# A change to a kernel

A Trainium2 kernel in raw Bass. Each change is traced through the code before it is run; then its result is given, and at the end why.

## The inputs

From the reference program:

~~~python
kernel_name = 'mk_cond_seq_d4_seqx_r4_9128f4'
~~~

The reference program's inputs, by name, type and shape:

~~~text
x: float32 [64, 64, 256]
cond_1024: float32 [64, 256]
fside_BxSx3_0: float32 [64, 64, 3]
L0_cond_W_mod: float32 [256, 1536]
L0_cond_b_mod: float32 [1536]
L0_cond_W_qkv: float32 [256, 3072]
L0_cond_W_out: float32 [1024, 256]
L0_cond_b_out: float32 [256]
L0_cond_W1: float32 [256, 1024]
L0_cond_b1: float32 [1024]
L0_cond_W2: float32 [1024, 256]
L0_cond_b2: float32 [256]
L1_cond_norm1_w: float32 [256]
L1_cond_qkv_w: float32 [768, 256]
L1_cond_q_norm_w: float32 [16]
L1_cond_k_norm_w: float32 [16]
L1_cond_proj_w: float32 [256, 256]
L1_cond_proj_b: float32 [256]
L1_cond_norm2_w: float32 [256]
L1_cond_w1: float32 [682, 256]
L1_cond_w3: float32 [682, 256]
L1_cond_w2: float32 [256, 682]
L1_cond_ada_w: float32 [1536, 256]
L1_cond_ada_b: float32 [1536]
L2_cond_in_proj_w: float32 [768, 256]
L2_cond_in_proj_b: float32 [768]
L2_cond_out_w: float32 [256, 256]
L2_cond_out_b: float32 [256]
L2_cond_mlp_w1: float32 [1024, 256]
L2_cond_mlp_b1: float32 [1024]
L2_cond_mlp_w2: float32 [256, 1024]
L2_cond_mlp_b2: float32 [256]
L2_cond_film_w: float32 [1536, 256]
L2_cond_film_b: float32 [1536]
L2_cond_tg_fc_w: float32 [1024, 256]
L2_cond_tg_fc_b: float32 [1024]
L2_cond_tg_out_w: float32 [256, 512]
L2_cond_tg_out_b: float32 [256]
L3_cond_ln_g: float32 [256]
L3_cond_ln_b: float32 [256]
L3_cond_W1: float32 [256, 256]
L3_cond_b1: float32 [256]
L3_cond_W2: float32 [256, 8192]
L3_cond_b2: float32 [8192]
~~~

## The kernel

This version passes the check below. Parts that the changes do not touch are left out, as marked.

~~~python
import numpy as np
import concourse.bass as bass
from concourse import mybir
from contextlib import ExitStack
F32 = mybir.dt.float32
F32R = mybir.dt.float32r
ACT = mybir.ActivationFunctionType
ALU = mybir.AluOpType
AXX = mybir.AxisListType.X
LN_EXP = "natural_log_exp_and_others"
P = 128
B, T, D = 64, 64, 256
N = B * T
DH = D // P
CH = 512
NCH = N // CH
CB = CH // T
# ... lines 18 to 30 left out
class Count:
    def __init__(self, handle):
        self.h, self.base = handle, CREDIT
    def at(self, n):
        return n + self.base
    def passed(self, n):
        self.base += n
def cond_stack_kernel(nc, io):
    ctx = ExitStack()
    with ctx:
# ... lines 41 to 50 left out
        MOD = [sb(f"MOD{l}", [P, 6, DH, B]) for l in range(3)]
# ... lines 52 to 63 left out
        f_xs, f_xh, f_xl, f_mean, f_d, f_dd, f_ss, f_sqh, f_sql, f_var, f_v, f_ln, f_rs = [
            count(n) for n in ("f_xs", "f_xh", "f_xl", "f_mean", "f_d", "f_dd", "f_ss", "f_sqh", "f_sql", "f_var", "f_v", "f_ln", "f_rs")]
        f_n1, f_n2, f_n3, f_n, f_m, f_h, f_hh, f_hl, h_done = [
            count(n) for n in ("f_n1", "f_n2", "f_n3", "f_n", "f_m", "f_h", "f_hh", "f_hl", "h_done")]
# ... lines 68 to 73 left out
        q_sb, ka_sb, kd_sb, va_sb, vd_sb = [count(n) for n in ("q_sb", "ka_sb", "kd_sb", "va_sb", "vd_sb")]
# ... lines 75 to 101 left out
        with ExitStack() as sc:
# ... lines 103 to 125 left out
            with nc.Block() as block:
                small = [(cT[:], io["condT"].rearrange("(k p) b -> p k b", p=P)), (bm[:], io["b_mods"]), (n12[:], io["norm_w"]),
                         (ident[:], io["ident"]), (hmask[:], io["hmask"]), (pos[:], io["pos"]),
                         (ada[:], io["cond"]), (bias_cols[:], io["bias_cols"]), (tgb[:], io["tg_b"]),
                         (gB[:], io["ln_gb"].rearrange("(o a) d -> o a d", o=1).to_broadcast([B, 2, D])),
                         (b1[:], io["l3_b1"]), (b2c[:], io["l3_b2c"]),
                         (b2r[:], io["l3_b2r"].rearrange("(o a) n -> o a n", o=1).to_broadcast([B, 2, D * RANK])),
# ... lines 133 to 228 left out
                def _(dve):
# ... lines 230 to 233 left out
                    step(nc.vector.tensor_reduce(st[:, 0:1], ada[:], AXX, ALU.add))
# ... lines 235 to 237 left out
                    step(nc.vector.tensor_reduce(st[:, 1:2], ada[:], AXX, ALU.add))
                    nc.vector.tensor_scalar(st[:, 2:3], st[:, 1:2], 1.0 / D, 1e-5, ALU.mult, ALU.add).then_inc(s_max.h, 1)
# ... lines 240 to 242 left out
                    step(nc.vector.tensor_scalar(an2[:], an, float(np.float32(1 / (2 * np.pi))), 12582912.0, ALU.mult, ALU.add))
                    step(nc.vector.tensor_scalar(an2[:], an2[:], 12582912.0, None, ALU.subtract))
                    for part in io["two_pi"]:
                        step(nc.vector.scalar_tensor_tensor(out=an.rearrange("p t a -> p (t a)"), in0=an2[:].rearrange("p t a -> p (t a)"),
                                                            scalar=-part, in1=an.rearrange("p t a -> p (t a)"), op0=ALU.mult, op1=ALU.add))
# ... lines 248 to 251 left out
                    nc.vector.tensor_scalar(an3[:], an3[:], -1.0, float(np.float32(np.pi / 2)), ALU.mult, ALU.add).then_inc(qk_n.h, 1)
                    for l in range(3):
                        for h in range(2):
                            u = l * 2 + h
                            dve.wait_ge(q_ps.h, q_ps.at(u + 1))
                            nc.vector.tensor_tensor(
                                MOD[l][:, 3 * h:3 * h + 3].rearrange("p a k b -> p (a k) b"),
                                bk[u % 2][:, 0:6 * B].rearrange("p (m b) -> p m b", b=B),
                                bm[:, l, 6 * h:6 * h + 6].unsqueeze(2).to_broadcast([P, 6, B]), ALU.add).then_inc(k_ps.h, 1)
                            dve.wait_ge(k_ps.h, k_ps.at(u + 1))
                            i = SC_A if h == 0 else SC_M
                            if l == 1:
                                for k in range(DH):
                                    step(nc.vector.tensor_scalar(MOD[l][:, i, k], MOD[l][:, i, k], 1.0, n12[:, h, k:k + 1], ALU.add, ALU.mult))
                            else:
                                step(nc.vector.tensor_scalar(MOD[l][:, i], MOD[l][:, i], 1.0, None, ALU.add))
# ... lines 268 to 270 left out
                    nc.vector.tensor_tensor(ada2[:], ada[:], gB[:, 1], ALU.add).then_inc(s_sub.h, 1)
                    for q in range(2):
                        for h in range(DH):
                            u = q * 2 + h
                            dve.wait_ge(a_ps.h, a_ps.at(u + 1))
                            nc.vector.tensor_tensor(
                                As[:, q, h].rearrange("p b r -> p r b"), BK[u % 2][:].rearrange("p (r b) -> p r b", b=B),
                                b2c[:, q, h].unsqueeze(2).to_broadcast([P, RANK, B]), ALU.add).then_inc(g_act.h, 1)
                    for q in range(2):
                        for n in range(4):
                            u = q * 4 + n
                            dve.wait_ge(s_ready.h, s_ready.at(u + 1))
                            nc.vector.tensor_tensor(Bs[:, q, n * 512:(n + 1) * 512], S2[0:B, u % 2, :],
                                                    b2r[:, q, n * 512:(n + 1) * 512], ALU.add).then_inc(g_hi.h, 1)
                    step_v.pending = step.n[0]
            d_in.passed(16 * n_small); w_in.passed(96); w_hi.passed(64); w_lo.passed(64)
            q_ps.passed(6); t4_ps.passed(1); o_ps.passed(1); a_ps.passed(4); s_ready.passed(8)
            q_sb.passed(1); p_exp.passed(1); step_a.passed(4); pt_sb.passed(1); o_sb.passed(1)
            step_v.passed(step_v.pending); ka_sb.passed(1); s_max.passed(1); qk_n.passed(1); k_ps.passed(6)
            s_sub.passed(1); g_act.passed(4); g_hi.passed(8); out_dma.passed(64)
        def tok(c):
            return bass.ds(c * CH, CH)
        def load_split(sp_list, scope):
# ... lines 294 to 309 left out
            def passed():
                w_st[0].passed(16 * ((n + 1) // 2)); w_st[1].passed(16 * (n // 2)); w_hi.passed(n); w_lo.passed(n)
            return sync, scalar, vector, n, passed
        class Front:
            def __init__(self, scope, l, i_sh, i_sc, centred, eps, mean_bank, var_bank, free_mean, free_var, h_free, keep_h=True, preload=False):
                tag = f"{nc.next_id()}"
                self.preload = preload
                self.l, self.i_sh, self.i_sc, self.centred, self.eps = l, i_sh, i_sc, centred, eps
                self.mean_bank, self.var_bank, self.free_mean, self.free_var, self.h_free = mean_bank, var_bank, free_mean, free_var, h_free
# ... lines 319 to 322 left out
                self.Tm = sb("Tm" + tag, [P, DH, CH], F32, scope)
                self.V1, self.V2, self.V3 = [sb(f"V{i}" + tag, [P, CH], F32, scope) for i in range(3)]
                self.H32 = [sb(f"H32_{i}" + tag, [P, DH, CH], F32, scope) for i in range(2 if keep_h else 1)]
                self.HH = [sb(f"HH_{i}" + tag, [P, DH, CH], F32R, scope) for i in range(2)]
                self.HL = [sb(f"HL_{i}" + tag, [P, DH, CH], F32R, scope) for i in range(2)]
            def h32(self, p):
                return self.H32[p % len(self.H32)]
            def _by_batch(self, i):
                return MOD[self.l][:, i]
# ... lines 332 to 335 left out
            def act_square(self, act, c):
                act.wait_ge(f_h.h, f_h.at(c))
                if self.centred:
                    act.wait_ge(f_d.h, f_d.at(c + 1))
                nc.scalar.activation(self.Tm[:], self.Dv[:] if self.centred else X[:, :, tok(c)], ACT.Square).then_inc(f_dd.h, 1)
# ... lines 341 to 344 left out
            def act_rstd(self, act, c):
                if self.preload:
                    nc.scalar.preload_act_table_set(LN_EXP)
                act.wait_ge(f_v.h, f_v.at(c + 1))
                nc.scalar.activation(self.V2[:], self.V1[:], ACT.Ln).then_inc(f_ln.h, 1)
                act.wait_ge(f_ln.h, f_ln.at(c + 1))
# ... lines 351 to 356 stand in the diff
                nc.gpsimd.tensor_tensor(self.XS[:], X[:, 0, tok(c)], X[:, 1, tok(c)], ALU.add).then_inc(f_xs.h, 1)
            def pool_xl(self, pool, c):
                pool.wait_ge(f_xh.h, f_xh.at(c + 1))
                nc.gpsimd.tensor_tensor(self.FB[:], self.XS[:], self.FA[:].bitcast(F32), ALU.subtract).then_inc(f_xl.h, 1)
            def pool_ss(self, pool, c):
                pool.wait_ge(f_dd.h, f_dd.at(c + 1))
                if not self.centred:
                    pool.wait_ge(f_sql.h, f_sql.at(c))
                nc.gpsimd.tensor_tensor(self.XS[:], self.Tm[:, 0], self.Tm[:, 1], ALU.add).then_inc(f_ss.h, 1)
# ... lines 366 to 378 stand in the diff
            def pe_mean(self, pe, c):
                if self.centred:
                    pe.wait_ge(f_xl.h, f_xl.at(c + 1))
                    self.free_mean(pe, c)
                    self._sum(self.mean_bank).then_inc(f_mean.h, 1)
            def pe_var(self, pe, c):
                pe.wait_ge(f_sql.h, f_sql.at(c + 1))
                self.free_var(pe, c)
                self._sum(self.var_bank).then_inc(f_var.h, 1)
# ... lines 388 to 394 stand in the diff
                dve.wait_ge(f_var.h, f_var.at(c + 1))
                nc.vector.tensor_scalar(self.V1[:], self.var_bank, self.eps, None, ALU.add).then_inc(f_v.h, 1)
            def dve_norm(self, dve, c):
                dve.wait_ge(f_rs.h, f_rs.at(c + 1))
                nc.vector.scalar_tensor_tensor(out=self.V3[:], in0=self.V2[:], scalar=-0.5, in1=self.V2[:], op0=ALU.mult, op1=ALU.mult).then_inc(f_n1.h, 1)
                dve.wait_ge(f_n1.h, f_n1.at(c + 1))
                nc.vector.tensor_tensor(self.V3[:], self.V3[:], self.V1[:], ALU.mult).then_inc(f_n2.h, 1)
                dve.wait_ge(f_n2.h, f_n2.at(c + 1))
                nc.vector.scalar_tensor_tensor(out=self.V3[:], in0=self.V3[:], scalar=1.5, in1=self.V2[:], op0=ALU.add, op1=ALU.mult).then_inc(f_n3.h, 1)
                dve.wait_ge(f_n3.h, f_n3.at(c + 1))
                r = self.V3[:].unsqueeze(1).to_broadcast([P, DH, CH])
# ... lines 406 to 422 stand in the diff
            def act_all(self, act, c, p, early=False):
                if self.centred:
                    self.act_xh(act, c)
                self.act_square(act, c)
                self.act_sqh(act, c)
                if not early:
                    self.act_rstd(act, c)
                    self.act_hh(act, c, p)
            def pool_all(self, pool, c, early=False):
                if self.centred:
                    self.pool_xs(pool, c)
                    self.pool_xl(pool, c)
# ... lines 435 to 455 stand in the diff
                body(2 * j + 1, 1, 2)
            body(NCH - 2, 0, 1)
            body(NCH - 1, 1, 0)
        def split3(out, w_hi_ap, w_lo_ap, x_hi, x_lo, first, last):
            nc.tensor.matmul(out, w_lo_ap, x_hi, start=first, stop=False)
# ... lines 461 to 466 left out
        def residual_half(c, l, m, i_g, bcol, RT, bank):
            nc.vector.scalar_tensor_tensor(
                out=RT[:, m].rearrange("p (b t) -> p b t", t=T), in0=bank[:, m].rearrange("p (b t) -> p b t", t=T),
                scalar=bias_cols[:, bcol + m:bcol + m + 1],
                in1=MOD[l][:, i_g, m, bass.ds(c * CB, CB)].unsqueeze(2).to_broadcast([P, CB, T]),
                op0=ALU.add, op1=ALU.mult).then_inc(out_taken.h, 1)
        def residual_pool(pool, c, RT):
            pool.wait_ge(out_taken.h, out_taken.at(2 * c + 2))
            nc.gpsimd.tensor_tensor(spare[:, 0:1], RT[:, 0, 0:1], RT[:, 1, 0:1], ALU.add).then_inc(spare_done.h, 1)
            pool.wait_ge(spare_done.h, spare_done.at(1))
            nc.gpsimd.tensor_tensor(X[:, :, tok(c)], X[:, :, tok(c)], RT[:], ALU.add).then_inc(x_added.h, 1)
        def attention0():
            with ExitStack() as sc:
# ... lines 480 to 487 left out
                KB = [sb(f"KB0_{i}", [P, CB, 2, T], scope=sc) for i in range(2)]
                VB = [sb(f"VB0_{i}", [P, CB, 2, 2, DH0], scope=sc) for i in range(2)]
# ... lines 490 to 500 left out
                def pe_proj(pe, G, jj, c, p, first):
                    if jj == 0:
                        pe.wait_ge(f_hl.h, f_hl.at(c + 1))
# ... lines 504 to 520 left out
                def pe_v(pe, G, jj, c, p):
                    for hf in range(2):
# ... lines 523 to 526 left out
                        for b in range(CB // 2):
                            for k in range(DH):
                                for h2 in range(2):
                                    bb = hf * CB // 2 + b
                                    last = nc.tensor.matmul(BK[hf][h2 * T:(h2 + 1) * T, b * P:(b + 1) * P],
                                                            fr.h32(p)[:, k, bb * T:(bb + 1) * T], WV[:, k, h2, jj:jj + 2, :],
# ... lines 533 to 555 left out
                def dve_v(dve, jj, c):
                    if jj % 2 == 0:
                        gr = c * 4 + jj // 2
                        for hf in range(2):
                            dve.wait_ge(v_ps.h, v_ps.at(2 * gr + hf + 1))
                            if not (isinstance(gr, int) and gr < 2):
# ... lines 562 to 568 stand in the diff
                    def body(c, p, more):
                        for j in range(2, PAIRS):
                            step(c, j, p, more)
                        for j in range(2):
                            step(c + 1, j, 1 - p, more, tail=True)
# ... lines 574 to 577 left out
                with nc.Block() as block:
# ... lines 579 to 584 left out
                    def _(pe):
                        for c in range(2):
# ... lines 587 to 590 left out
                            fr.pe_var(pe, c)
# ... lines 592 to 595 left out
                        def step(c, j, p, more, tail=False, first=False):
# ... lines 597 to 649 left out
                            if more == 2 and not first:
                                if j == M_MEAN:
                                    fr.pe_mean(pe, c + 2)
                                if j == M_VAR:
                                    fr.pe_var(pe, c + 1)
# ... lines 655 to 658 left out
                    def _(act):
# ... lines 660 to 666 left out
                        def step(c, j, p, more, tail=False, first=False):
# ... lines 668 to 685 left out
                            if more and not tail and not first and j == M_NORM:
                                fr.act_rstd(act, c + 1)
                            if more and not tail and j == M_HH:
                                fr.act_hh(act, c + 1, 1 - p)
# ... lines 690 to 700 left out
                    def _(dve):
                        fr.dve_all(dve, 0, 0)
                        fr.dve_all(dve, 1, 1, early=True)
                        fr.dve_v(dve, 1)
# ... lines 705 to 707 left out
                        dve_v(dve, 0, 0)
                        def step(c, j, p, more, tail=False, first=False):
                            g = c * PAIRS + j
                            if more or not tail:
# ... lines 712 to 716 left out
                                nc.vector.tensor_tensor(SP[j % 2][:].rearrange("p t a k -> p (t a) k"), sv,
                                                        mx[:, j % 2].unsqueeze(2).to_broadcast([P, TL * 2, T]), ALU.subtract).then_inc(s_sub.h, 1)
                            weights = (more or not tail or j == 0) and not (first and j == 0)
                            if weights:
                                i = (j + 1) % 2
                                dve.wait_ge(p_exp.h, p_exp.at(g))
                                nc.vector.tensor_reduce(sm[:, i], SP[i][:].rearrange("p t a k -> p (t a) k"), AXX, ALU.add).then_inc(p_sum.h, 1)
                                dve.wait_ge(p_sum.h, p_sum.at(g))
                                nc.vector.reciprocal(rs[:, i], sm[:, i]).then_inc(p_rec.h, 1)
# ... lines 726 to 733 stand in the diff
                                dve_proj(dve, g + 1, jn, cn)
                            if weights:
                                dve.wait_ge(o_ps.h, o_ps.at(g))
                                dve.wait_ge(p_rec.h, p_rec.at(g))
                                dve.wait_ge(ot_ps.h, ot_ps.at(g - 1))
                                nc.vector.tensor_tensor(OT[:], O.rearrange("p (a d) -> p a d", d=DH0),
                                                        rs[:, i].unsqueeze(2).to_broadcast([P, TL * 2, DH0]), ALU.mult).then_inc(o_sb.h, 1)
                            if ahead:
                                dve_v(dve, jn, cn)
                            if more and not tail and not first and j == M_NORM:
                                fr.dve_norm(dve, c + 1)
                            if more and not tail and j == M_HL:
                                fr.dve_hl(dve, c + 1, 1 - p)
                            if more == 2 and not first:
                                if not tail and j == M_D - 1:
                                    fr.dve_d(dve, c + 2)
                                if tail and j == M_VAR:
                                    fr.dve_v(dve, c + 1)
# ... lines 752 to 758 left out
                    def _(pool):
                        for i in range(2):
                            nc.gpsimd.memset(KB[i][:], 0.0).then_inc(step_p.h, 1)
                            nc.gpsimd.memset(VB[i][:], 0.0).then_inc(step_p.h, 1)
                        fr.pool_all(pool, 0)
                        fr.pool_all(pool, 1, early=True)
                        def body(c, p, more):
# ... lines 766 to 772 stand in the diff
                                fr.pool_sql(pool, c + 2)
                            residual_pool(pool, c, RT)
                        chunks(pool, body)
                fr.passed(); l_passed(); d_in.passed(16); step_p.passed(4)
                n = NCH * PAIRS
                for c in (q_ps, k_ps, q_sb, ka_sb, kd_sb, s_ready, s_max, s_sub, p_exp, p_sum, p_rec, pt_ps, pt_sb, o_ps, o_sb,
                          ot_ps, ot_hi, ot_lo, out_ready, v_ps, va_sb, vd_sb):
                    c.passed(n)
                out_taken.passed(2 * NCH); x_added.passed(NCH)
        def feed_forward(tag, l, kind, n_m, ins1, in2, centred, eps, bcol_in, bcol_out):
            with ExitStack() as sc:
# ... lines 784 to 787 left out
                h_free = lambda e, c: None if isinstance(c, int) and c < 2 else e.wait_ge(a_ps.h, a_ps.at(n_m * (c - 1)))
                MB, VBK = S2[:, 0, :], S2[:, 1, :]
                fr = Front(sc, l, SH_M, SC_M, centred, eps, MB, VBK,
                           lambda pe, c: pe.wait_ge(f_d.h, f_d.at(c)), lambda pe, c: pe.wait_ge(f_v.h, f_v.at(c)), h_free, keep_h=False, preload=True)
# ... lines 792 to 808 left out
                def h_x(eng, c, p):
                    if eng is nc.scalar:
                        if not (isinstance(c, int) and c < 2):
                            h_free(eng, c)
                        nc.scalar.activation(fr.HH[p][:], X[:, :, tok(c)], ACT.Copy).then_inc(f_hh.h, 1)
                    else:
# ... lines 815 to 824 stand in the diff
                    @block.sync
                    def _(sp):
                        l_sync(sp)
                    @block.tensor
                    def _(pe):
                        def up(G, m, c, p, first):
                            if m == 0:
                                pe.wait_ge(f_hl.h, f_hl.at(c + 1))
# ... lines 833 to 841 left out
                        if not gate:
                            for c in range(2):
                                fr.pe_mean(pe, c)
                                fr.pe_var(pe, c)
                        pe.wait_ge(w_lo.h, w_lo.at(n_w))
                        up(0, 0, 0, 0, True)
                        def body(c, p, more):
                            for m in range(n_m):
# ... lines 850 to 863 left out
                                if more == 2 and not gate and m == M_SQL:
                                    fr.pe_var(pe, c + 2)
                        chunks(pe, body)
                    @block.scalar
                    def _(act):
# ... lines 869 to 874 left out
                        def body(c, p, more):
                            for m in range(n_m):
# ... lines 877 to 893 left out
                                if more and m == M_RSTD:
                                    fr.act_rstd(act, c + 1)
                                if more and m == M_HH:
                                    fr.act_hh(act, c + 1, 1 - p)
# ... lines 898 to 906 left out
                    def _(dve):
# ... lines 908 to 913 left out
                        def body(c, p, more):
                            for m in range(n_m):
                                g = c * n_m + m
                                gf = Gf[m % 2][:]
                                if not gate and more and m == M_VAR:
                                    fr.dve_v(dve, c + 1)
# ... lines 920 to 933 left out
                                dve.wait_ge(g_hi.h, g_hi.at(g + 1))
                                nc.vector.tensor_tensor(Gl[m % 2][:], gf, Gh[m % 2][:].bitcast(F32), ALU.subtract).then_inc(g_lo.h, 1)
                                if gate:
                                    if more and m == 0:
                                        h_x(dve, c + 1, 1 - p)
# ... lines 939 to 946 stand in the diff
                                    fr.dve_d(dve, c + 2)
                            dve.wait_ge(g_used.h, g_used.at((c + 1) * n_m))
                            if gate:
                                for mo in range(DH):
                                    nc.vector.scalar_tensor_tensor(out=X[:, mo, tok(c)], in0=O2[:, mo, :], scalar=bias_cols[:, bcol_out + mo:bcol_out + mo + 1],
                                                                   in1=X[:, mo, tok(c)], op0=ALU.add, op1=ALU.add).then_inc(out_taken.h, 1)
# ... lines 953 to 956 left out
                    def _(pool):
                        if not gate:
                            fr.pool_all(pool, 0)
                            fr.pool_all(pool, 1, early=True)
                        def body(c, p, more):
# ... lines 962 to 968 stand in the diff
                                fr.pool_ss(pool, c + 2)
                                fr.pool_sql(pool, c + 2)
                            residual_pool(pool, c, RT)
                        if not gate:
                            chunks(pool, body)
                if gate:
                    f_hh.passed(NCH); f_hl.passed(NCH)
                else:
                    fr.passed(); x_added.passed(NCH)
                l_passed()
                n = NCH * n_m
                for c in (a_ps, g_hi, g_lo, g_used):
                    c.passed(n)
                g_act.passed(2 * n if gate else n)
                if kind != "gelu":
                    g_mul.passed(n)
                out_taken.passed(2 * NCH)
        def attention12(l):
            with ExitStack() as sc:
# ... lines 988 to 1021 left out
                def pe_proj(pe, tt, t, c, p, first):
                    if t == 0:
                        pe.wait_ge(f_hl.h, f_hl.at(c + 1))
# ... lines 1025 to 1031 left out
                def pe_v(pe, tt, t, c, p, first):
                    if not first:
                        pe.wait_ge(va_sb.h, va_sb.at(tt)); pe.wait_ge(vd_sb.h, vd_sb.at(tt))
                    for b in range(2):
                        for k in range(DH):
                            for h2 in range(2):
                                last = nc.tensor.matmul(VBK[h2 * T:(h2 + 1) * T, b * P:(b + 1) * P],
                                                        fr.h32(p)[:, k, t * P + b * T:t * P + (b + 1) * T], WV[:, k, h2],
# ... lines 1040 to 1060 left out
                def dve_v(dve, tt, t):
                    dve.wait_ge(v_ps.h, v_ps.at(tt + 1))
                    if not (isinstance(tt, int) and tt < 2):
                        dve.wait_ge(o_ps.h, o_ps.at(tt - 3))
                    if l == 2:
                        for half in range(2):
                            nc.vector.tensor_tensor(VB[t][half * T:(half + 1) * T, :, :, half, 0:DH1], v_src(half),
                                                    VBI[half * T:(half + 1) * T].unsqueeze(1).to_broadcast([T, 2, PAIRS, DH1]),
                                                    ALU.add).then_inc((va_sb, vd_sb)[half].h, 1)
                    else:
                        nc.vector.tensor_copy(VB[t][T:P, :, :, 1, 0:DH1], v_src(1)).then_inc(vd_sb.h, 1)
                def dve_sum(dve, tt):
                    if l == 1:
                        dve.wait_ge(sq_sb.h, sq_sb.at(tt + 1))
                        nc.vector.tensor_reduce(SS[:, 0], SQ[:], AXX, ALU.add).then_inc(ss_sum.h, 1)
                        dve.wait_ge(ss_sum.h, ss_sum.at(tt + 1))
                        nc.vector.tensor_scalar(SS[:, 0], SS[:, 0], 1.0 / DH1, 1e-6, ALU.mult, ALU.add).then_inc(ss_eps.h, 1)
                def dve_qk(dve, tt, t):
                    qk = QKB[:].rearrange("p (h d) -> p h d", d=DH1)
                    if l == 1:
# ... lines 1081 to 1085 left out
                        nc.vector.scalar_tensor_tensor(out=SS[:, 3], in0=SS[:, 2], scalar=1.5, in1=SS[:, 1], op0=ALU.add, op1=ALU.mult).then_inc(ss_r.h, 1)
# ... lines 1087 to 1091 left out
                    if l == 1:
                        nc.vector.tensor_tensor(QN[t % 2][:], qk, SS[:, 3].unsqueeze(2).to_broadcast([P, 2 * H, DH1]), ALU.mult).then_inc(qk_n.h, 1)
                    else:
                        nc.vector.tensor_tensor(QN[t % 2][:], qk, WN[:], ALU.add).then_inc(qk_n.h, 1)
                def pool_rope(pool, tt, t):
                    pool.wait_ge(qk_n.h, qk_n.at(tt + 1))
                    q = QN[t % 2]
                    if l == 1:
# ... lines 1100 to 1102 left out
                        cs = rope_c1[:, bass.ds(tt, 1), :].to_broadcast([P, 2 * H, n])
                        sn = rope_s1[:, bass.ds(tt, 1), :].rearrange("p o (a i) -> p o a i", i=2)
                        qv = q[:, :, 0:n].rearrange("p h (a i) -> p h a i", i=2)
                        bv = RB[:, :, 0:n].rearrange("p h (a i) -> p h a i", i=2)
                        halves = [(bv[:, :, :, i], qv[:, :, :, 1 - i], sn[:, :, :, i].to_broadcast([P, 2 * H, n // 2])) for i in range(2)]
                    else:
                        n = DH1
                        cs = RC[:, 0:1, :].to_broadcast([P, 2 * H, n])
                        halves = [(RB[:, :, 8 * i:8 * i + 8], q[:, :, 8 - 8 * i:16 - 8 * i], RC[:, 1:2, 8 * i:8 * i + 8].to_broadcast([P, 2 * H, 8]))
# ... lines 1112 to 1118 left out
                    nc.gpsimd.tensor_tensor(q[:, :, 0:n], RA[:, :, 0:n], RB[:, :, 0:n], ALU.add).then_inc(rc.h, 1)
# ... lines 1120 to 1128 left out
                with nc.Block() as block:
                    @block.sync
                    def _(sp):
                        sp.dma_start(WV[:], io[f"l{l}_wv"].rearrange("(k p) (a n) -> p k a n", p=P, a=2)).then_inc(d_in.h, 16)
                        sp.dma_start(WN[:], io[f"l{l}_qkrow"].rearrange("(o h) d -> o h d", o=1).to_broadcast([P, 2 * H, DH1])).then_inc(d_in.h, 16)
                        if l == 2:
                            for half in range(2):
                                sp.dma_start(VBI[half * T:(half + 1) * T], io["l2_vrow"][half:half + 1].to_broadcast([T, PAIRS, DH1])).then_inc(d_in.h, 16)
# ... lines 1137 to 1140 left out
                    def _(pe):
                        for c in range(2):
                            fr.pe_mean(pe, c)
                            fr.pe_var(pe, c)
# ... lines 1145 to 1198 left out
                        def step(c, t, p, more, tail=False, first=False):
# ... lines 1200 to 1202 left out
                            if more or not tail:
                                pe.wait_ge(q_sb.h, q_sb.at(tt + 1))
                                pe.wait_ge(kd_sb.h, kd_sb.at(2 * tt + 2))
                                pe.wait_ge(s_sub.h, s_sub.at(tt))
                                for g in range(2):
                                    for b in range(2):
                                        last = nc.tensor.matmul(SB_[b * T:(b + 1) * T, g, :], QT[t % 2][:, g, b * T:(b + 1) * T],
                                                                KB[t % 2][:, g, b].rearrange("p h k -> p (h k)"), start=True, stop=True)
# ... lines 1211 to 1216 stand in the diff
                            if ahead(t, more, tail, 1):
                                qk_t(pe, tt + 1, (t + 1) % TL)
                            if t != 1 and not first:
                                out_t(pe, tt - 2, (t - 2) % TL, 2)
                            if ahead(t, more, tail, 2):
                                pe_v(pe, tt + 2, (t + 2) % TL, c + (t + 2) // TL, (p + (t + 2) // TL) % 2, False)
                            if not first:
# ... lines 1224 to 1231 stand in the diff
                                    pe.wait_ge(f_v.h, f_v.at(c + more))
                                project(1, 0)
                                out_t(pe, tt - 1, prev, 1)
                        for t in range(2):
                            pe_proj(pe, t, t, 0, 0, t == 0)
# ... lines 1237 to 1241 left out
                    def _(act):
# ... lines 1243 to 1257 left out
                        def step(c, t, p, more, tail=False, first=False):
                            tt = c * TL + t
                            prev = (t - 1) % TL
                            if ahead(t, more, tail, 2):
                                act_square(act, tt + 2)
                                act_root(act, tt + 2)
                            if not first:
                                for i, bank in enumerate((TR_PA, TR_PB)):
# ... lines 1266 to 1271 stand in the diff
                                fr.act_sqh(act, c + 2)
                            if ahead(t, more, tail, 1):
                                q_t(tt + 1, (t + 1) % TL)
                            if t != 1 and not first:
                                oh(tt - 2, (t - 2) % TL, c)
# ... lines 1277 to 1292 stand in the diff
                            act_root(act, t)
                        q_t(0, 0)
                        fr.act_rstd(act, 1)
                        step(0, 0, 0, 2, first=True)
                        chunks(act, steps(step, lambda c, more: None))
                    @block.vector
                    def _(dve):
                        fr.dve_all(dve, 0, 0)
                        fr.dve_all(dve, 1, 1, early=True)
                        fr.dve_v(dve, 1)
# ... lines 1303 to 1305 left out
                        def spread_k(tt, t):
                            dve.wait_ge(q_sb.h, q_sb.at(tt + 1))
                            dve.wait_ge(s_ready.h, s_ready.at(tt - 1))
                            for g in range(2):
                                src = TR_T4[:, (2 + g) * P:(3 + g) * P].rearrange("p (b k) -> p b k", b=2)
                                nc.vector.tensor_tensor(KB[t % 2][:, g], src.unsqueeze(2).to_broadcast([P, 2, 8, T]),
                                                        hmask[:].unsqueeze(1).unsqueeze(3).to_broadcast([P, 2, 8, T]), ALU.mult).then_inc(kd_sb.h, 1)
# ... lines 1313 to 1316 left out
                        def step(c, t, p, more, tail=False, first=False):
# ... lines 1318 to 1323 left out
                                sv = SB_[:].rearrange("p g (h k) -> p (g h) k", k=T)
                                nc.vector.tensor_reduce(mx[:, t % 2], sv, AXX, ALU.max).then_inc(s_max.h, 1)
                            if ahead(t, more, tail, 2):
                                dve_qk(dve, tt + 2, (t + 2) % TL)
                            if more or not tail:
# ... lines 1329 to 1336 stand in the diff
                                ol(tt - 2, (t - 2) % TL)
                            if more and t == 1:
# ... lines 1339 to 1346 stand in the diff
                                dve.wait_ge(o_ps.h, o_ps.at(tt))
                                ov = O.rearrange("p (h d) -> p h d", d=DH1 + 1)
                                nc.vector.reciprocal(rs[:], ov[:, :, DH1]).then_inc(p_rec.h, 1)
                                dve.wait_ge(p_rec.h, p_rec.at(tt))
                                dve.wait_ge(ot_ps.h, ot_ps.at(tt - 1))
# ... lines 1352 to 1359 stand in the diff
                                dve.wait_ge(out_ready.h, out_ready.at(2 * c + i + 1))
                                residual_half(c, l, m, G_A, BC[f"b_out{l}"], RT, O2)
                        for t in range(2):
                            dve_sum(dve, t)
                            dve_v(dve, t, t)
# ... lines 1365 to 1367 left out
                        fr.dve_norm(dve, 1)
                        chunks(dve, steps(step, residual))
                    @block.gpsimd
                    def _(pool):
# ... lines 1372 to 1383 left out
                        def step(c, t, p, more, tail=False, first=False):
# ... lines 1385 to 1388 left out
                                fr.pool_ss(pool, c + 2)
                            if ahead(t, more, tail, 2):
                                pool_rope(pool, tt + 2, (t + 2) % TL)
                            if more == 2 and t == 1 and l == 2:
                                fr.pool_xl(pool, c + 2)
# ... lines 1394 to 1400 stand in the diff
                for c in (q_ps, v_ps, t4_ps, q_sb, va_sb, vd_sb, qk_n, rc, ra, s_ready, s_max, s_sub, p_exp, p_rec, o_ps, o_sb, ot_ps, ot_hi, ot_lo):
                    c.passed(NT)
                for c in (kd_sb, pt_ps, pt_sb, rb):
                    c.passed(2 * NT)
                if l == 1:
                    for c in (qk_w, sq_sb, ss_sum, ss_eps, ss_ln, ss_exp, ss_n1, ss_n2, ss_r):
                        c.passed(NT)
                out_ready.passed(2 * NCH); out_taken.passed(2 * NCH); x_added.passed(NCH)
        def low_rank():
            with ExitStack() as sc:
# ... lines 1411 to 1418 left out
                def mask(c):
                    return bmask[:, CB * (c % 2):CB * (c % 2) + CB].unsqueeze(2).to_broadcast([P, CB, T])
                with nc.Block() as block:
                    @block.sync
                    def _(sp):
# ... lines 1424 to 1429 left out
                        for c in range(NCH):
                            sp.wait_ge(x_added.h, x_added.at(2 * c + 2))
                            sp.dma_start(outT[:, :, c * CH:(c + 1) * CH], XO[c % 2][:]).then_inc(out_st[c % 2].h, 16)
                        sp.wait_ge(out_st[0].h, out_st[0].at(8 * NCH))
                        sp.wait_ge(out_st[1].h, out_st[1].at(8 * NCH))
                    @block.tensor
                    def _(pe):
                        pe.wait_ge(d_in.h, d_in.at(80))
                        for c in range(NCH):
# ... lines 1439 to 1460 left out
                    def _(act):
                        for c in range(NCH):
# ... lines 1463 to 1468 left out
                    def _(dve):
                        dve.wait_ge(d_in.h, d_in.at(80))
                        for c in range(NCH):
# ... lines 1472 to 1480 left out
                            for m in range(DH):
                                dve.wait_ge(o_ps.h, o_ps.at(2 * c + m + 1))
                                nc.vector.tensor_tensor(XO[c % 2][:, m], O2[:, m, :], X[:, m, c * CH:(c + 1) * CH], ALU.add).then_inc(x_added.h, 1)
# ... lines 1484 to 1556 left out
~~~

## The check

Each version is built for the chip and then run in the instruction-level simulator with its race detector on. The run must end, and the outputs must be finite and agree with the reference within bounds. A version can fail by a data race, a semaphore race, a deadlock, NaN or inf, wrong values, a read of memory that it has not written, or a refusal by the build. The simulator fills memory that was never written with NaN and refuses most reads of bytes that still belong to an earlier tile.

## Change 1, to the kernel above

~~~diff
--- before.py
+++ after.py
@@ -351,6 +351,7 @@
                 nc.scalar.activation(self.V2[:], self.V2[:], ACT.Exp, scale=-0.5).then_inc(f_rs.h, 1)
             def act_hh(self, act, c, p):
                 act.wait_ge(f_h.h, f_h.at(c + 1))
+                act.wait_ge(f_hl.h, f_hl.at(c))
                 nc.scalar.activation(self.HH[p][:], self.h32(p)[:], ACT.Copy).then_inc(f_hh.h, 1)
             def pool_xs(self, pool, c):
                 pool.wait_ge(f_sql.h, f_sql.at(c))
@@ -366,13 +367,20 @@
             def pool_sql(self, pool, c):
                 pool.wait_ge(f_sqh.h, f_sqh.at(c + 1))
                 nc.gpsimd.tensor_tensor(self.FB[:], self.XS[:], self.FA[:].bitcast(F32), ALU.subtract).then_inc(f_sql.h, 1)
-            def pool_scale(self, pool, c):
+            def pool_h(self, pool, c, p):
                 pool.wait_ge(f_n.h, f_n.at(c + 1))
-                pool.wait_ge(f_sql.h, f_sql.at(c + 1))
                 for k in range(DH):
                     m = MOD[self.l][:, self.i_sc, k, bass.ds(c * CB, CB)].unsqueeze(2).to_broadcast([P, CB, T])
                     nc.gpsimd.tensor_tensor(self.Tm[:, k].rearrange("p (b t) -> p b t", t=T),
                                             self.Dv[:, k].rearrange("p (b t) -> p b t", t=T), m, ALU.mult).then_inc(f_m.h, 1)
+                pool.wait_ge(f_m.h, f_m.at(2 * c + 2))
+                self.h_free(pool, c)
+                h = self.h32(p)
+                for k in range(DH):
+                    m = MOD[self.l][:, self.i_sh, k, bass.ds(c * CB, CB)].unsqueeze(2).to_broadcast([P, CB, T])
+                    last = nc.gpsimd.tensor_tensor(h[:, k].rearrange("p (b t) -> p b t", t=T),
+                                                   self.Tm[:, k].rearrange("p (b t) -> p b t", t=T), m, ALU.add)
+                last.then_inc(f_h.h, 1)
             def _sum(self, bank):
                 nc.tensor.matmul(bank, mean_w[:], self.FB[:], start=True, stop=False)
                 return nc.tensor.matmul(bank, mean_w[:], self.FA[:], start=False, stop=True)
@@ -388,7 +396,7 @@
             def dve_d(self, dve, c):
                 if self.centred:
                     dve.wait_ge(f_mean.h, f_mean.at(c + 1))
-                    dve.wait_ge(f_m.h, f_m.at(2 * c))
+                    dve.wait_ge(f_h.h, f_h.at(c))
                     nc.vector.tensor_tensor(self.Dv[:], X[:, :, tok(c)], self.mean_bank.unsqueeze(1).to_broadcast([P, DH, CH]),
                                             ALU.subtract).then_inc(f_d.h, 1)
             def dve_v(self, dve, c):
@@ -406,17 +414,8 @@
                 if self.centred:
                     nc.vector.tensor_tensor(self.Dv[:], self.Dv[:], r, ALU.mult).then_inc(f_n.h, 1)
                 else:
-                    dve.wait_ge(f_m.h, f_m.at(2 * c))
+                    dve.wait_ge(f_h.h, f_h.at(c))
                     nc.vector.tensor_tensor(self.Dv[:], X[:, :, tok(c)], r, ALU.mult).then_inc(f_n.h, 1)
-            def dve_h(self, dve, c, p):
-                dve.wait_ge(f_m.h, f_m.at(2 * c + 2))
-                self.h_free(dve, c)
-                h = self.h32(p)
-                for k in range(DH):
-                    m = MOD[self.l][:, self.i_sh, k, bass.ds(c * CB, CB)].unsqueeze(2).to_broadcast([P, CB, T])
-                    last = nc.vector.tensor_tensor(h[:, k].rearrange("p (b t) -> p b t", t=T),
-                                                   self.Tm[:, k].rearrange("p (b t) -> p b t", t=T), m, ALU.add)
-                last.then_inc(f_h.h, 1)
             def dve_hl(self, dve, c, p):
                 dve.wait_ge(f_hh.h, f_hh.at(c + 1))
                 nc.vector.tensor_tensor(self.HL[p][:], self.h32(p)[:], self.HH[p][:].bitcast(F32), ALU.subtract).then_inc(f_hl.h, 1)
@@ -435,21 +434,20 @@
                 self.pool_ss(pool, c)
                 self.pool_sql(pool, c)
                 if not early:
-                    self.pool_scale(pool, c)
+                    self.pool_h(pool, c, 0)
             def dve_all(self, dve, c, p, early=False):
                 self.dve_d(dve, c)
                 if not early:
                     self.dve_v(dve, c)
                     self.dve_norm(dve, c)
-                    self.dve_h(dve, c, p)
                     self.dve_hl(dve, c, p)
             def passed(self):
                 if self.centred:
                     for c in (f_xs, f_xh, f_xl, f_mean, f_d):
                         c.passed(NCH)
+                f_m.passed(2 * NCH)
                 for c in (f_dd, f_ss, f_sqh, f_sql, f_var, f_v, f_ln, f_rs, f_n1, f_n2, f_n3, f_n, f_h, f_hh, f_hl):
                     c.passed(NCH)
-                f_m.passed(2 * NCH)
         def chunks(eng, body):
             with eng.Fori(0, NCH // 2 - 1) as j:
                 body(2 * j, 0, 2)
@@ -562,7 +560,7 @@
                                 dve.wait_ge(o_ps.h, o_ps.at(2 * gr - 2))
                             nc.vector.tensor_copy(VB[(jj // 2) % 2][T:P, 4 * hf:4 * hf + 4, :, 1, :],
                                                   BK[hf][T:P, :].rearrange("p (b r d) -> p b r d", b=4, r=2)).then_inc(vd_sb.h, 1)
-                M_NORM, M_H, M_HH, M_HL = 2, 4, 4, 5
+                M_NORM, M_HH, M_HL = 2, 4, 5
                 M_XH, M_MEAN, M_D, M_SQ, M_SQH = 3, 4, 5, 5, 6
                 M_SQL, M_VAR = 7, 1
                 def steps(step, residual):
@@ -726,8 +724,6 @@
                             if not first:
                                 dve.wait_ge(ot_hi.h, ot_hi.at(g - 1))
                                 nc.vector.tensor_tensor(OL[:], TRB[:], OH[:].bitcast(F32), ALU.subtract).then_inc(ot_lo.h, 1)
-                            if more and not tail and j == M_H:
-                                fr.dve_h(dve, c + 1, 1 - p)
                             ahead = (not tail and (more or j < PAIRS - 1)) or (tail and more)
                             if ahead:
                                 cn, jn, pn = nxt(c, j, p)
@@ -766,7 +762,7 @@
                             if more == 2:
                                 fr.pool_xs(pool, c + 2)
                             if more:
-                                fr.pool_scale(pool, c + 1)
+                                fr.pool_h(pool, c + 1, 1 - p)
                             if more == 2:
                                 fr.pool_xl(pool, c + 2)
                                 fr.pool_ss(pool, c + 2)
@@ -815,10 +811,10 @@
                         eng.wait_ge(f_hh.h, f_hh.at(c + 1))
                         nc.vector.tensor_tensor(fr.HL[p][:], X[:, :, tok(c)], fr.HH[p][:].bitcast(F32), ALU.subtract).then_inc(f_hl.h, 1)
                 if centred:
-                    M_VAR, M_RSTD, M_NORM, M_H, M_HH, M_HL = 0, 0, 1, 3, 3, 4
+                    M_VAR, M_RSTD, M_NORM, M_HH, M_HL = 0, 0, 1, 4, 4
                     M_XH, M_MEAN, M_D, M_SQ, M_SQH, M_SQL = 1, 3, 4, 5, 6, 7
                 else:
-                    M_VAR, M_RSTD, M_NORM, M_H, M_HH, M_HL = 0, 0, 1, 2, 3, 3
+                    M_VAR, M_RSTD, M_NORM, M_HH, M_HL = 0, 0, 1, 3, 3
                     M_SQ, M_SQH, M_SQL = 3, 4, 5
                 dual = n_in == 2
                 with nc.Block() as block:
@@ -939,8 +935,6 @@
                                     continue
                                 if more and m == M_NORM:
                                     fr.dve_norm(dve, c + 1)
-                                if more and m == M_H:
-                                    fr.dve_h(dve, c + 1, 1 - p)
                                 if more and m == M_HL:
                                     fr.dve_hl(dve, c + 1, 1 - p)
                                 if more == 2 and centred and m == M_D:
@@ -962,7 +956,7 @@
                             if more == 2 and centred:
                                 fr.pool_xs(pool, c + 2)
                             if more:
-                                fr.pool_scale(pool, c + 1)
+                                fr.pool_h(pool, c + 1, 1 - p)
                             if more == 2:
                                 if centred:
                                     fr.pool_xl(pool, c + 2)
@@ -1211,6 +1205,8 @@
                                 last.then_inc(s_ready.h, 1)
                             if more == 2 and t == 2:
                                 fr.pe_mean(pe, c + 2)
+                            if more == 2 and tail:
+                                fr.pe_var(pe, c + 1)
                             prev = (t - 1) % TL
                             if not first:
                                 weights_t(pe, tt - 1, prev, more or not tail)
@@ -1224,8 +1220,6 @@
                                 if t == 1:
                                     pe.wait_ge(out_taken.h, out_taken.at(2 * c))
                                 weigh(pe, tt - 1, prev)
-                            if more == 2 and t == 3:
-                                fr.pe_var(pe, c + 2)
                             if tail:
                                 pe.wait_ge(ot_hi.h, ot_hi.at(tt - 2)); pe.wait_ge(ot_lo.h, ot_lo.at(tt - 2))
                                 if more:
@@ -1266,6 +1260,8 @@
                                     act.wait_ge(pt_ps.h, pt_ps.at(2 * tt - 1 + i))
                                     act.wait_ge(o_ps.h, o_ps.at(tt - 1))
                                     nc.scalar.activation(PT[:, 4 * i:4 * i + 4].rearrange("p r q -> p (r q)"), bank[:], ACT.Copy).then_inc(pt_sb.h, 1)
+                            if more and t == 1:
+                                fr.act_hh(act, c + 1, 1 - p)
                             if more == 2 and t == 1 and l == 2:
                                 fr.act_xh(act, c + 2)
                             if more == 2 and t == 3:
@@ -1277,16 +1273,14 @@
                             if more or not tail:
                                 act.wait_ge(s_sub.h, s_sub.at(tt + 1))
                                 nc.scalar.activation(SP[t % 2][:], SP[t % 2][:], ACT.Exp, scale=DH1 ** -0.5).then_inc(p_exp.h, 1)
-                            if more and t == 1:
-                                fr.act_hh(act, c + 1, 1 - p)
                             if ahead(t, more, tail, 2):
                                 act_v(act, tt + 2, (t + 2) % TL)
                             if tail:
                                 oh(tt - 1, prev, c)
                             if more == 2 and t == 2:
                                 fr.act_square(act, c + 2)
-                            if more == 2 and t == 3:
-                                fr.act_rstd(act, c + 2)
+                            if more == 2 and tail:
+                                fr.act_rstd(act, c + 1)
                         for t in range(2):
                             act_square(act, t)
                             act_v(act, t, t)
@@ -1329,8 +1323,8 @@
                                 dve.wait_ge(s_max.h, s_max.at(tt + 1))
                                 dve.wait_ge(pt_ps.h, pt_ps.at(2 * tt - 2))
                                 nc.vector.tensor_tensor(SP[t % 2][:], sv, mx[:, t % 2].unsqueeze(2).to_broadcast([P, H, T]), ALU.subtract).then_inc(s_sub.h, 1)
-                            if more and t == 1:
-                                fr.dve_h(dve, c + 1, 1 - p)
+                            if more == 2 and tail:
+                                fr.dve_v(dve, c + 1)
                             if ahead(t, more, tail, 1):
                                 spread_k(tt + 1, (t + 1) % TL)
                             if t != 1 and not first:
@@ -1339,8 +1333,6 @@
                                 fr.dve_hl(dve, c + 1, 1 - p)
                             if more == 2 and t == 2:
                                 fr.dve_d(dve, c + 2)
-                            if more == 2 and tail:
-                                fr.dve_norm(dve, c + 1)
                             if ahead(t, more, tail, 2):
                                 dve_v(dve, tt + 2, (t + 2) % TL)
                             if not first:
@@ -1352,8 +1344,8 @@
                                 nc.vector.tensor_tensor(OT[:], ov[:, :, 0:DH1], rs[:].unsqueeze(2).to_broadcast([P, H, DH1]), ALU.mult).then_inc(o_sb.h, 1)
                             if tail:
                                 ol(tt - 1, prev)
-                            if more == 2 and t == 3:
-                                fr.dve_v(dve, c + 2)
+                            if more == 2 and tail:
+                                fr.dve_norm(dve, c + 1)
                         def residual(c, more):
                             dve.wait_ge(x_added.h, x_added.at(c))
                             for i, m in enumerate((1, 0)):
@@ -1394,7 +1386,7 @@
                             if more == 2 and t == 3:
                                 fr.pool_sql(pool, c + 2)
                             if more == 2 and t == 0:
-                                fr.pool_scale(pool, c + 1)
+                                fr.pool_h(pool, c + 1, p if tail else 1)
                         step(0, 0, 0, 2, first=True)
                         chunks(pool, steps(step, lambda c, more: residual_pool(pool, c, RT)))
                 fr.passed(); l_passed(); d_in.passed(n_d); step_p.passed(2 * TL); step_a.passed(TL)
~~~

### Trace

1. Hunks, in order.
   - `act_hh`: new wait on `f_hl.at(c)`.
   - `pool_scale` becomes `pool_h(c, p)`: scale `Dv` into `Tm`, wait `f_m`, call `h_free(pool, c)`, write `h32(p)`, increment `f_h`. The wait on `f_sql` goes.
   - `dve_d` and the uncentred norm wait on `f_h.at(c)` in place of `f_m.at(2 * c)`.
   - `dve_h` is removed. `pool_all` calls `pool_h(pool, c, 0)`, `dve_all` drops its call, and the `f_m` count moves within `passed`.
   - attention0: `M_H` and the DVE call go, and Pool calls `pool_h(pool, c + 1, 1 - p)`.
   - feed_forward: new constants, the DVE call goes, and Pool calls `pool_h(pool, c + 1, 1 - p)`.
   - attention12: `pe_var` moves from t == 3 (c + 2) to tail (c + 1). `act_hh` moves earlier in t == 1. `act_rstd` and `dve_v` move to tail, and `dve_norm` goes to the end of tail. Pool calls `pool_h(pool, c + 1, p if tail else 1)`.

2. Operands of `pool_h`. `Tm`, `Dv`, `MOD` and `H32` are all made by `sb(...)`, so they are in SBUF. GpSimd has no PSUM port, and none is used. Each Q7 core serves its own 16 partitions; the add reads the same partitions that the multiply wrote, and `pool.wait_ge(f_m.h, f_m.at(2 * c + 2))` also stands between them. Legal.

3. Does dropping the `f_sql` wait expose `Tm`? `pool_ss(c)` reads `Tm` on Pool. `f_n` for chunk c follows `f_rs`, `f_ln`, `f_v`, `f_var`, and `pe_var` waits `f_sql.at(c + 1)`. So `f_n.at(c + 1)` implies it. On the other side `act_square(c)` waits `f_h.at(c)`, now raised after the add has read `Tm`. Both directions hold.

4. Is `Dv` safe? `dve_d(c)` waits `f_h.at(c)`. Chunk c-1's multiply reads `Dv` before its add, and the add is what raises `f_h`. This is a later point than `f_m.at(2 * c)`, so the cover is stronger.

5. feed_forward uses `keep_h=False`, one H32. Can Pool write chunk 1 while DVE or ACT still reads chunk 0? Pool needs `f_n.at(2)`, raised by `dve_norm(1)` in body 0 at m = 1. `dve_hl(0)` stood before it on the strict-FIFO DVE queue, and it had waited for `f_hh.at(1)`. In a middle trip, `pool_h(c + 1)` needs norm(c + 1), issued after `dve_hl(c)` of body c-1. The single buffer is free each time. `h_free` for chunk 2 is `a_ps.at(n_m)`, chunk 0's matmuls, which precede chunk 1's, so no cycle appears.

6. The new wait in `act_hh`: chunk 0 waits `f_hl.at(0)`, satisfied at once. Chunk c + 1 waits for `dve_hl(c)`, issued one chunk earlier. The last, chunk NCH-1 = 7, waits `f_hl.at(7)`, raised by chunk 6. No deadlock.

7. Constants in feed_forward. Centred: ACT does `act_hh` at m = 4, DVE does `dve_hl` at 4 then `dve_d(c + 2)` at 4, and the square is at 5. `dve_d` waits `f_h.at(c + 2)`, raised by `pool_h(c + 1)`, which needs only norm(c + 1) from m = 1. Uncentred: `act_hh` and `dve_hl` at 3 on their own queues. No circular wait.

8. attention12 tail ordering. Take the tail step for chunk 1, more = 2. PE runs `pe_var(2)` after the score matmuls, needing `f_sql.at(3)` from Pool's t == 3. DVE then does `dve_v(2)` and ACT does `act_rstd(2)` after `oh`. DVE's `ol` precedes `dve_norm(2)`. PE waits `f_v.at(c + more)` = `f_v.at(3)` before `project(1, 0)`, and `dve_v(2)` gives exactly that. `pool_h(2)` waits `f_n.at(3)` from the end of that DVE step. `act_hh(2)` at t == 1 of chunk 1 waits `f_h.at(3)`. The chain runs forward.

9. Which slot does `pool_h` fill there? For `first`: c = 0, call `pool_h(1, 1)`. `act_hh(act, c + 1, 1 - p)` at t == 1 with c = 0, p = 0 reads `h32(1)`. Match.

10. The tail call is `pool_h(c + 1, p)`. What is p in a tail step of attention12? Its `steps` is left out. The PE step prints a use that is live at t = 0: `pe_v(pe, tt + 2, (t + 2) % TL, c + (t + 2) // TL, (p + (t + 2) // TL) % 2, False)`. TL is CH/P = 4 tiles, so in tail `(t + 2) // TL` = 0 and it reads `h32(p)` for chunk c itself. In the passing kernel p must therefore be the parity of the tail's own c. attention0's printed `step(c + 1, j, 1 - p, more, tail=True)` has the same convention. A rewrite of p inside PE's left-out lines 1200 to 1202, or a different `steps`, cannot be excluded.

11. Run with that: body(0, 0, 2), tail step c = 1, p = 1. Pool calls `pool_h(2, 1)`. Chunk 2 belongs in slot 0: at the next t == 1 ACT does `act_hh(act, 2, 1 - 1)`, reading `h32(0)`, and DVE's `dve_hl` also takes slot 0. Pool has overwritten H32[1], which holds chunk 1. Next tail, c = 2, p = 0: chunk 3 into H32[0] instead of 1. The error repeats.

12. Who still reads H32[1]? `act_hh(1)` and `dve_hl(1)` ran at t == 1 of chunk 0, before `dve_norm(2)`, so `f_n` covers them. PE is different. In the tail step of chunk 1 PE issues `pe_var(2)` first, then `pe_v` of tile 6 from H32[1], and in t == 1 `pe_v` of tile 7 from H32[1]. Pool's `f_n.at(3)` goes back only to `pe_var(2)` and to the DVE's output work of that step, which follows `o_ps.at(tt)` for an earlier tile. Nothing printed makes Pool wait for tile 7. `h_free(pool, 2)` is left out here; by its role it waits for chunk 0's readers of slot 0, two chunks back, not chunk 1's. If it did wait for all of chunk 1, values would be wrong instead.

13. Does a single H32 in attention12 rescue it? The Front call is left out; the default is `keep_h=True`, two buffers, and `pe_v` passes a parity to `fr.h32`. With one buffer, writing chunk 2 while tile 7 is unread would be a hazard of the same kind unless `h_free` covers it.

14. Weighing. The first fault met is Pool's write to H32[1] for chunk 2, unordered against PE's reads for tiles 6 and 7 of chunk 1. Wrong values through the stale `h32(0)` come later. The main doubt is the left-out `steps`: `p if tail else 1` would be right if tail received the body's unflipped p, but the printed `pe_v` argument speaks against that. A data race is the expected first failure.

Verdict before the run: it fails with a data race (chance of passing: 30 in 100).

### Result

The version failed with a data race.

~~~text
RaceCondition: Single-core race (core 0)
READ(H32_16694) without proper synchronization with prior op WRITE(H32_16694) which is Pool instruction #233, but this READ is only synchronized with Pool instructions through #230.
Prior Instruction I-9833 :  PL TensorTensor out=[dt.float32@H32_16694_set:[[1024, 128], [1, 512]]] in=[dt.float32@Tm6694_set:[[1024, 128], [1, 512]], dt.float32@MOD1_set:R[Pool_tmp_9836][[768, 128], [1, 8], [0, 64]]] op=AluOpType.add 
Current Instruction I-7268 :  PE Matmult wait:S[vd_sb]>=R[PE_tmp_7229] out=[dt.float32@bank1_set:[[512, 64], [1, 128]]] in=[dt.float32@WVa1_set:[[512, 128], [1, 128]], dt.float32@H32_16694_set+384:[[1024, 128], [1, 64]]] start_tensor_calc=True stop_tensor_calc=False tile_size=(128, 64) tile_position=(0, 0) 
~~~

## Trying a fix

Steps 11 and 12 found it. `H32_16694` is `H32[1]`; Pool #233 is the add that `p if tail else 1` sends there, and `pe_v` reads offset 384, tile 3, synchronised only through #230. The repair must supply slot `1 - p`, the one `act_hh` reads.

~~~diff
--- before.py
+++ after.py
@@ -1387,5 +1387,5 @@
                                 fr.pool_sql(pool, c + 2)
                             if more == 2 and t == 0:
-                                fr.pool_h(pool, c + 1, p if tail else 1)
+                                fr.pool_h(pool, c + 1, 1 - p)
                         step(0, 0, 0, 2, first=True)
                         chunks(pool, steps(step, lambda c, more: residual_pool(pool, c, RT)))
~~~

With `1 - p` the first call still fills slot 1, and the tail call for chunk 2 fills slot 0, which `act_hh` and `dve_hl` read. Chunk 1 stays whole for `pe_v`. No count, wait or space total changes. The remaining risk is the left-out `h_free` of attention12, now waited on by Pool, or a fault in the moved tail work that the race hid. Both look less likely than a pass. Chance of passing: 86 in 100.

The patched version passed the check.

The run confirms that the slot argument was the whole failure that this check finds; the patched version was not run on a chip. The patch cures the fault: Pool now fills the buffer that `act_hh` reads. It adds no wait and gives up neither an overlap nor a part of the change. The new wait `f_hl.at(c)` in `act_hh` stayed in throughout. That chunk 2's write to H32[0] comes after chunk 0's last read of it follows from `dve_v`'s wait on `v_ps.at(7)` before `dve_norm`; the pass bears it out.

## Why change 1 failed

A chunk's producer and its consumers must name the same buffer, and a write must be ordered after the last read of the buffer it fills. Before the change `fr.dve_h(dve, c + 1, 1 - p)` wrote the buffer that chunk c does not use, and called `self.h_free(dve, c)` before the write.

A chip would be harmed: by the code, PE can read chunk 2's data for chunk 1, and even with lucky timing H32[0] would stay stale. Not run.

The trace in hindsight. The forecast was right. Steps 10 and 11 decided it, inferring the tail's p from `pe_v` and running `pool_h(2, 1)`.

Step 12 is false in "goes back only to `pe_var(2)` and to the DVE's output work". In that tail step `dve_v(dve, tt + 2, ...)` with tt = 4 waits `v_ps.at(7)`, tile 6's product, before `dve_norm`. Tile 6 is therefore ordered, and step 14's "for tiles 6 and 7" should be tile 7 alone.

Step 7 is false in "needs only norm(c + 1)". `pool_h(c + 1)` also calls `h_free`, which in feed_forward waits `a_ps.at(n_m * c)`, the matmuls of chunk c - 1. Those do not need `dve_d(c + 2)`, so its conclusion of no circular wait stands.

Step 10 rested on left-out `steps`, step 12 on left-out `h_free`, and step 13 on a default argument. The buffer's name in the message bears out two buffers, and the race shows that `h_free` gave no cover. The pass with `1 - p` supports the reading of p. Step 14's stale `h32(0)` was not seen in a run; the patched version lacks it.

To carry over. When a producer of a double buffer moves to another engine or its call site changes, compute its slot argument for the first, body and tail calls and match it with the consumers' slot for the same chunk. Then look for a wait covering the last reader of the slot it writes.
